# A change to a kernel

A Trainium2 kernel in raw Bass. Each change is traced through the code before it is run; then its result is given, and at the end why.

## The inputs

The reference program's inputs, by name, type and shape:

~~~text
x: float32 [8, 128, 512]
itok_B_2_6: int32 [8]
L0_cond_W_gate: float32 [1376, 512]
L0_cond_W_up: float32 [1376, 512]
L0_cond_W_down: float32 [512, 1376]
L0_cond_A_gate: float32 [1, 16, 16, 512]
L0_cond_B_gate: float32 [1, 16, 1376, 16]
L0_cond_A_up: float32 [1, 16, 16, 512]
L0_cond_B_up: float32 [1, 16, 1376, 16]
L0_cond_A_down: float32 [1, 16, 16, 1376]
L0_cond_B_down: float32 [1, 16, 512, 16]
L0_ffn_weight_q: int32 [512, 512]
L0_ffn_scale: float32 [512, 4]
L0_ffn_zero_point: float32 [512, 4]
L0_ffn_bias: float32 [512]
~~~

## The kernel

This version passes the check below. Parts that the changes do not touch are left out, as marked.

~~~python
from contextlib import ExitStack
import concourse.bass as bass
from concourse import mybir
F32 = mybir.dt.float32
F32R = mybir.dt.float32r
I32 = mybir.dt.int32
ALU = mybir.AluOpType
ACT = mybir.ActivationFunctionType
P = 128
Q = 32
NB, T, H, F, R = 8, 128, 512, 1376, 16
NT = NB * T
HALF = NT // 2
KT = H // P
FB = F // Q
FT = -(-FB // 4)
FQ = FT * Q
F3 = 3 * FQ
LAST = F - F3
NL = LAST // Q
KL = 3 * Q
PAIRS = NB // 2
PT = 2 * T
LORA_SCALE = 0.5
WARM_UPS = 8
PROLOGUE_TILES = 3
def adaln_ffn(nc, x, idx, w_gate, w_up, w_down, a_gate, b_gate, a_up, b_up, a_down, b_down,
# ... lines 28 to 34 left out
    with ExitStack() as ctx:
        size = 212736
        arena = ctx.enter_context(nc.sbuf_tensor("arena", [P, size // 4], F32))
# ... lines 38 to 41 left out
        def room(name, nbytes):
            places[name] = base + top[0]
            top[0] += nbytes
            assert top[0] <= size, (name, top[0])
        def at(name, place, shape, dt=F32, plus=0):
            return nc.alloc_sbuf_tensor_at(name, shape, dt, offset=places[place] + plus)
        room("tokens", 2 * KT * NT * 4)
        room("act", 2 * FT * NT * 4)
        room("wring", 2 * 2 * 2 * KT * P * 4)
        room("wx", 2 * 2 * KT * P * 4)
        room("wy", 2 * KT * P * 4)
        room("temps", 4 * HALF * 4)
        room("by", 2 * FQ * 4 * 4)
        room("bhl", 2 * 2 * P * 4)
        room("sring", 2 * PAIRS * 2 * P * 4)
        room("ady", PAIRS * FQ * 4)
        room("adring", 2 * 2 * P * 4)
        room("tstack", 2 * NT * 4)
        room("wd0", 2 * (FT - 1) * P * 4 + PAIRS * 2 * P * 4)
        room("mask", PT * 4)
        room("sz", 2 * 4 * KT * 4)
        xt_hi = at("xt_hi", "tokens", [P, KT, NT], F32R)
        xt_lo = at("xt_lo", "tokens", [P, KT, NT], F32R, KT * NT * 4)
        dt_hi = at("dt_hi", "tokens", [P, KT, NT], F32R)
        dt_lo = at("dt_lo", "tokens", [P, KT, NT], F32R, KT * NT * 4)
        act_hi = at("act_hi", "act", [P, FT, NT], F32R)
        act_lo = at("act_lo", "act", [P, FT, NT], F32R, FT * NT * 4)
        early = 2 * NT * 4
        x_in = at("x_in", "act", [P, NB, H], F32, early)
        a_in = at("a_in", "act", [P, 2, H], F32, early + 16384)
        w_first = at("w_first", "act", [P, 2, H], F32, early + 20480)
        ad_rows = at("ad_rows", "act", [P, F], F32, early + 24576)
        ident = at("ident", "act", [P, P], F32, early + 30208)
        idx_all = at("idx_all", "act", [P, NB], I32, early + 30720)
        row_off = at("row_off", "act", [P, NB], F32, early + 30752)
        own = at("own", "act", [P, NB], F32, early + 30784)
        row_all = at("row_all", "act", [P, NB], F32, early + 30816)
        row_own = at("row_own", "act", [P, NB], F32, early + 30848)
        row_sum = at("row_sum", "act", [P, 1], F32, early + 30912)
        row_id = at("row_id", "act", [P, 1], mybir.dt.uint32, early + 30880)
        low = FT * NT * 4 + early
        b_in = at("b_in", "act", [P, 2, 2, FB * R], F32, low)
        a_hi = at("a_hi", "act", [P, KT, PAIRS, 2, Q], F32R, low + 11264)
        a_lo = at("a_lo", "act", [P, KT, PAIRS, 2, Q], F32R, low + 11264 + 4096)
        ad_in = at("ad_in", "act", [P, PAIRS, FQ], F32, low + 11264 + 8192)
        w_in = at("w_in", "wx", [P, 2, 2, 4, P])
        w_tr = at("w_tr", "wy", [P, 2, KT, P])
        w_hi = at("w_hi", "wring", [P, 2, 2, KT, P], F32R)
        w_lo = at("w_lo", "wring", [P, 2, 2, KT, P], F32R, 2 * 2 * KT * P * 4)
        silu = at("silu", "temps", [P, 2, HALF])
        actf = at("actf", "temps", [P, 2, HALF], F32, 2 * HALF * 4)
        b_tr = at("b_tr", "by", [P, 2, 4 * FQ])
        b_hi = at("b_hi", "bhl", [P, 2, P], F32R)
        b_lo = at("b_lo", "bhl", [P, 2, P], F32R, 2 * P * 4)
        b_stack = at("b_stack", "sring", [P, 2, PAIRS, 2, P], F32R)
        ad_tr = at("ad_tr", "ady", [P, PAIRS, FT, Q])
        ad_parts = at("ad_parts", "adring", [P, 2, 2, 2, 2, Q], F32R)
        ad_tail = at("ad_tail", "sring", [P, 2, 2, 2, Q], F32R, PAIRS * 2 * P * 4)
        t_stack = at("t_stack", "tstack", [P, 2, NT], F32R)
        bd_tr = at("bd_tr", "tstack", [P, PAIRS, KT, P])
        bd_in = at("bd_in", "wd0", [P, PAIRS, 2, 4, KT * R])
        t_val = at("t_val", "wd0", [P, 2, PT], F32, 8192)
        t_hi = at("t_hi", "wd0", [P, 2, PT], F32R, 8192 + 2048)
        t_lo = at("t_lo", "wd0", [P, 2, PT], F32R, 8192 + 4096)
        mask = at("mask_t", "mask", [P, PT])
        wd_in = at("wd_in", "by", [P, 4, FQ])
        wd_tr = at("wd_tr", "by", [P, FT, P], F32, 4 * FQ * 4)
        part = (FT - 1) * P * 4
        wd_hi = [at(f"wd_hi{s}", p, [P, FT - 1, P], F32R) for s, p in enumerate(("wd0", "wring"))]
        wd_lo = [at(f"wd_lo{s}", p, [P, FT - 1, P], F32R, part) for s, p in enumerate(("wd0", "wring"))]
        wl_hi = [at(f"wl_hi{s}", p, [P, PAIRS, P], F32R, 2 * part) for s, p in enumerate(("wd0", "wring"))]
        wl_lo = [at(f"wl_lo{s}", p, [P, PAIRS, P], F32R, 2 * part + PAIRS * P * 4)
                 for s, p in enumerate(("wd0", "wring"))]
        td_a = [at(f"td_a{h}", p, [P, HALF]) for h, p in enumerate(("wy", "temps"))]
# ... lines 116 to 118 left out
        wq_tr = at("wq_tr", "wy", [P, 2, H])
        wq_hi = at("wq_hi", "tstack", [P, KT, H], F32R)
        wq_lo = at("wq_lo", "sring", [P, KT, H], F32R)
        scale_t = at("scale_t", "sz", [P, 16])
        zero_t = at("zero_t", "sz", [P, 16], F32, 64)
        bias_t = at("bias_t", "bhl", [P, H])
        res = at("res", "wx", [P, 4, H])
        def bank(name):
            return ctx.enter_context(nc.psum_tensor(name, [P, HALF], F32))
        gate_ps = [bank(f"gate_ps{h}") for h in range(2)]
        up_ps = [bank(f"up_ps{h}") for h in range(2)]
        td_ps = [bank(f"td_ps{h}") for h in range(2)]
        down_ps = [bank(f"down_ps{h}") for h in range(2)]
        x_ps = [[up_ps[0], up_ps[1], gate_ps[1], td_ps[0]], [up_ps[1], gate_ps[1]] + td_ps]
        w_ps = [td_ps[1], down_ps[0]]
        a_ps = [down_ps[1], down_ps[0]]
        t_ps = down_ps
        y_ps = gate_ps + up_ps
        def sem(name):
            return ctx.enter_context(nc.semaphore(name))
        x_landed = [sem(f"x_landed{c}") for c in range(4)]
        first_landed = [sem(f"first_landed{g}") for g in range(2)]
        w_landed = [sem(f"w_landed{s}") for s in range(2)]
        up_landed = [sem(f"up_landed{s}") for s in range(2)]
        a_landed = [sem(f"a_landed{g}") for g in range(2)]
        b_landed = sem("b_landed")
        b_up_landed = sem("b_up_landed")
        ad_landed, bd_landed = (sem(n + "_landed") for n in ("ad", "bd"))
        idx_landed = sem("idx_landed")
        rows_made = sem("rows_made")
        wd_landed, wq_landed, sz_landed, bias_landed = (sem(n) for n in ("wd_l", "wq_l", "sz_l", "bias_l"))
        res_landed = [sem(f"res_landed{s}") for s in range(4)]
        out_stored = [sem(f"out_stored{s}") for s in range(4)]
        consts = sem("consts")
        ident_made = sem("ident_made")
        mask_made = sem("mask_made")
        x_tred, x_hied, x_loed = sem("x_tred"), sem("x_hied"), sem("x_loed")
        scratch_set = sem("scratch_set")
        first_tred = sem("first_tred")
        stack_hied, stack_loed = sem("stack_hied"), sem("stack_loed")
        ts_hied, ts_loed = sem("ts_hied"), sem("ts_loed")
        a_tred, a_hied, a_loed = sem("a_tred"), sem("a_hied"), sem("a_loed")
        w_tred, w_hied, w_loed = sem("w_tred"), sem("w_hied"), sem("w_loed")
        ad_moved = sem("ad_moved")
        b_tred, b_hied, b_loed = sem("b_tred"), sem("b_hied"), sem("b_loed")
        ad_tred, ad_hied, ad_loed = sem("ad_tred"), sem("ad_hied"), sem("ad_loed")
        bd_tred = sem("bd_tred")
        t_done, t_hied, t_loed = sem("t_done"), sem("t_hied"), sem("t_loed")
        bank_read = sem("bank_read")
        unit_done = sem("unit_done")
        silu_done, act_done, act_hied, act_loed = (sem(n) for n in ("silu_done", "act_done", "act_hied", "act_loed"))
        td_used = sem("td_used")
        td_done, td_copied, td_summed, td_masked, td_hied, td_loed = (
            sem(n) for n in ("td_done", "td_copied", "td_summed", "td_masked", "td_hied", "td_loed"))
        wd_tred, wd_hied, wd_loed = sem("wd_tred"), sem("wd_hied"), sem("wd_loed")
        down_done, down_hied = sem("down_done"), sem("down_hied")
        wq_zeroed, wq_scaled = sem("wq_zeroed"), sem("wq_scaled")
        wq_tred, wq_hied, wq_loed = sem("wq_tred"), sem("wq_hied"), sem("wq_loed")
        biased = sem("biased")
        y_done, y_added = sem("y_done"), sem("y_added")
        block = ctx.enter_context(nc.Block())
        W_LOAD = 4 * 2 * 16
        W_LAST = 4 * 16
        B_LOAD = 2 * 16
        def peeled(j):
            return j, (j + 1) // 2, j % 2
        def in_loop(i, step):
            first = PROLOGUE_TILES + step
            return i * 2 + first, i + (first + 1) // 2, first % 2
        ROUNDS = (FT - 2 - PROLOGUE_TILES) // 2
        def x_bank(xt, h, c):
            return xt[:, 2 * (c % 2):2 * (c % 2) + 2, h * HALF + c // 2 * PT:h * HALF + (c // 2 + 1) * PT]
        def load_x(eng, c):
            eng.dma_start(x_in[:, 2 * c:2 * c + 2, :], x[2 * c:2 * c + 2].rearrange("b t h -> t b h")
                         ).then_inc(x_landed[c], 16)
        def load_first(eng, g):
            eng.dma_start(w_first[0:KL, g, :], gu_w[g][0:F3, :].rearrange("(m j) h -> m j h", j=FT)[:, 0, :]
                         ).then_inc(first_landed[g], 16)
            eng.dma_start(w_first[KL:P, g, :], gu_w[g][F3:F, :].rearrange("(m j) h -> m j h", j=NL)[:, 0, :]
                         ).then_inc(first_landed[g], 16)
        def load_w(eng, landed, g, j, slot, last=False):
            three = gu_w[g][0:F3, :].rearrange("(a r j) (q c) -> q r a j c", a=3, r=Q, q=4)
            four = gu_w[g][F3:F, :].rearrange("(r j) (q c) -> q r j c", r=Q, q=4)
            for q in range(4):
                rows = slice(q * Q, (q + 1) * Q)
                eng.dma_start(w_in[rows, slot, g, 0:3, :], three[q, :, :, j, :]).then_inc(landed[slot], 16)
                if not last:
                    eng.dma_start(w_in[rows, slot, g, 3, :], four[q, :, j, :]).then_inc(landed[slot], 16)
        def load_ids(eng):
            regs = [eng.alloc_register(f"adapter{b}") for b in range(NB)]
            for b in range(0, NB, 4):
                eng.load(regs[b:b + 4], idx_row[0:1, b:b + 4])
            return [eng.snap(reg, min_val=0, max_val=R - 1) for reg in regs]
        def load_b(eng, landed, g, batches, ids):
            for b in batches:
                rows = slice(b // 2 * Q, (b // 2 + 1) * Q)
                src = gu_b[g][0, ids[b]]
                eng.dma_start(b_in[rows, g, b % 2, 0:3 * FT * R].rearrange("p (q c) -> p q c", q=3),
                              src[0:F3, :].rearrange("(q r j) c -> r q (j c)", q=3, r=Q)).then_inc(landed, 16)
                eng.dma_start(b_in[rows, g, b % 2, 3 * FT * R:FB * R],
                              src[F3:F, :].rearrange("(r j) c -> r (j c)", r=Q)).then_inc(landed, 16)
        @block.sync
        def _(sp):
            load_x(sp, 0)
            load_x(sp, 1)
            load_first(sp, 0)
            load_first(sp, 1)
            ids = load_ids(sp)
            load_b(sp, b_landed, 0, range(NB), ids)
            load_b(sp, b_landed, 1, range(NB // 2, NB), ids)
            load_w(sp, w_landed, 0, 1, 1)
            load_w(sp, w_landed, 1, 1, 1)
            load_w(sp, w_landed, 0, 2, 0)
            def period(tile):
                j, use, slot = tile
                sp.wait_ge(w_tred, j * 2)
                load_w(sp, w_landed, 0, j + 2, slot)
            for j in range(1, PROLOGUE_TILES):
                period(peeled(j))
            with sp.Fori(0, ROUNDS - 1) as i:
                for step in range(2):
                    period(in_loop(i, step))
            period(peeled(FT - 4))
            sp.wait_ge(w_tred, 2 * (FT - 3))
            load_w(sp, w_landed, 0, FT - 1, (FT - 1) % 2, last=True)
            sp.wait_ge(b_loed, FT)
            sp.wait_ge(stack_hied, FT)
            def load_wd(t):
                wd_rows = w_down.rearrange("(q r t) f -> t r q f", q=4, r=Q)[t]
                if t:
                    sp.wait_ge(wd_tred, t)
                for q in range(4):
                    n = FQ if q < 3 else LAST
                    sp.dma_start(wd_in[q * Q:(q + 1) * Q, :, 0:n],
                                 wd_rows[:, :, q * FQ:q * FQ + n]).then_inc(wd_landed, 16)
            load_wd(0)
            load_wd(1)
            sp.wait_ge(td_loed, 2)
            for q in range(4):
                sp.dma_start(wq_int[q * Q:(q + 1) * Q, :, :],
                             wq.rearrange("(b r) (q c) -> q r b c", r=Q, q=4)[q]).then_inc(wq_landed, 16)
            sp.wait_ge(stack_loed, FT)
            sp.dma_start(bias_t[:, :], bias.rearrange("(a n) -> a n", a=1).broadcast_to([P, H])).then_inc(bias_landed, 16)
            def load_res(n):
                if n >= 4:
                    sp.wait_ge(out_stored[n % 4], 16 * (n // 4))
                sp.dma_start(res[:, n % 4, :], x_flat[n * P:(n + 1) * P, :]).then_inc(res_landed[n % 4], 16)
            for n in range(4):
                load_res(n)
            load_wd(2)
            load_wd(3)
            for n in range(NB):
                sp.wait_ge(y_added, n + 1)
                sp.dma_start(out_flat[n * P:(n + 1) * P, :], res[:, n % 4, :]).then_inc(out_stored[n % 4], 16)
                if n + 4 < NB:
                    load_res(n + 4)
            for s in range(4):
                sp.wait_ge(out_stored[s], 16 * (NB // 4))
        @block.gpsimd
        def _(pool):
# ... lines 279 to 298 left out
            for table, dst, landed in ((a_gate, a_in[:, 0, :], a_landed[0]), (a_up, a_in[:, 1, :], a_landed[1]),
                                       (a_down, ad_rows[:, :], ad_landed)):
                pool.indirect_dma_start(
                    out=dst, out_offset=None, in_=table.rearrange("l a r n -> (l a r) n"),
                    in_offset=bass.IndirectOffsetOnAxis(ap=row_id[:, 0:1], axis=0)).then_inc(landed, 16)
            load_b(pool, b_up_landed, 1, range(NB // 2), ids)
            load_w(pool, up_landed, 1, 2, 0)
            def period(tile):
                j, use, slot = tile
                pool.wait_ge(w_tred, j * 2)
                load_w(pool, up_landed, 1, j + 2, slot)
            for j in range(1, PROLOGUE_TILES):
                period(peeled(j))
            for b in range(NB):
# ... lines 313 to 318 left out
            pool.wait_ge(w_tred, 2 * (FT - 3))
            load_w(pool, up_landed, 1, FT - 1, (FT - 1) % 2, last=True)
            for q in range(4):
                for src, dst in ((scale, scale_t), (zero_point, zero_t)):
# ... lines 323 to 329 left out
        def _(act):
            def x_part(h):
                for c in range(4):
                    act.wait_ge(x_tred, 4 * h + c + 1)
                    nc.scalar.copy(x_bank(xt_hi, h, c), x_ps[h][c][:, :].rearrange("p (k t) -> p k t", k=2)
                                   ).then_inc(x_hied, 1)
            def w_part(tile, quads=4):
                j, use, slot = tile
                for g in range(2):
                    act.wait_ge(w_tred, j * 2 + (g - 1))
                    nc.scalar.copy(w_hi[:, slot, g, :, 0:quads * Q], w_tr[:, g, :, 0:quads * Q]).then_inc(w_hied, 1)
            def b_part(tile, quads=4):
                j, use, slot = tile
                m = quads * Q
                src = b_tr[:, :, 0:quads * FQ].rearrange("p g (q j r) -> p g q j r", q=quads, j=FT)[:, :, :, j, :]
                def by_quad(ap):
                    return ap.rearrange("p g (q r) -> p g q r", q=quads)
                nc.scalar.copy(by_quad(b_hi[:, :, 0:m]), src).then_inc(b_hied, 1)
                for p in range(PAIRS):
                    for s in range(2):
                        last = nc.scalar.copy(by_quad(b_stack[s * Q:(s + 1) * Q, slot, p, :, 0:m]),
                                              src[p * Q:(p + 1) * Q])
                last.then_inc(stack_hied, 1)
            def t_part(h):
                act.wait_ge(bank_read, h + 1)
                nc.scalar.copy(t_hi[:, h, :], t_val[:, h, :]).then_inc(t_hied, 1)
                for p in range(2):
                    for g in range(2):
                        last = nc.scalar.copy(t_stack[0:Q, g, h * HALF + p * PT:h * HALF + (p + 1) * PT],
                                              t_val[(2 * p + g) * Q:(2 * p + g + 1) * Q, h, :])
                last.then_inc(ts_hied, 1)
            def ad_part(j, slot, rows=P):
                last = nc.scalar.copy(ad_parts[0:rows, slot, :, :, 0, :],
                                      ad_tr[0:rows, :, j, :].rearrange("p (h a) r -> p h a r", h=2))
                last.then_inc(ad_hied, 1)
            def ad_last():
                act.wait_ge(unit_done, 2 * (FT - 1))
                nc.scalar.copy(ad_tail[0:KL, :, :, 0, :],
                               ad_tr[0:KL, :, FT - 1, :].rearrange("p (h a) r -> p h a r", h=2)).then_inc(ad_hied, 1)
            def evacuate(j, halves=(0, 1)):
                for h in halves:
                    act.wait_ge(unit_done, j * 2 + (h + 1))
                    nc.scalar.activation(silu[:, h, :], gate_ps[h][:, :], ACT.Silu).then_inc(silu_done, 1)
                    act.wait_ge(act_done, j * 2 + (h + 1))
                    nc.scalar.copy(act_hi[:, j, h * HALF:(h + 1) * HALF], actf[:, h, :]).then_inc(act_hied, 1)
            def evacuate_last():
                j = FT - 1
                for h in range(2):
                    act.wait_ge(unit_done, 2 * j + h + 1)
                    nc.scalar.activation(silu[0:KL, h, :], gate_ps[h][0:KL, :], ACT.Silu).then_inc(silu_done, 1)
                    act.wait_ge(act_done, 2 * j + h + 1)
                    nc.scalar.copy(act_hi[0:KL, j, h * HALF:(h + 1) * HALF], actf[0:KL, h, :]).then_inc(act_hied, 1)
            act.wait_ge(scratch_set, 1)
            nc.scalar.activation(silu[0:1, 0, P:P + 1], silu[0:1, 0, 0:1], ACT.Silu)
            act.wait_ge(x_landed[0], 16)
            load_x(act, 2)
            load_x(act, 3)
            x_part(0)
            for g in range(2):
                act.wait_ge(first_tred, g + 1)
                nc.scalar.copy(w_hi[:, 0, g, :, :], w_ps[g][:, :].rearrange("p (k m) -> p k m", k=KT)
                               ).then_inc(w_hied, 1)
            x_part(1)
            for g in range(2):
                act.wait_ge(a_tred, g + 1)
                nc.scalar.copy(a_hi[:, :, :, g, :],
                               a_ps[g][:, :].rearrange("p (k a c) -> p k a c", k=KT, a=PAIRS)).then_inc(a_hied, 1)
            t_part(0)
            act.wait_ge(b_tred, 2)
            b_part(peeled(0))
            t_part(1)
            def period(tile, after, quads=4):
                j, use, slot = tile
                if not isinstance(j, int) or j >= 1:
                    act.wait_ge(unit_done, j * 2)
                w_part(after, quads)
                if isinstance(j, int) and j < 2:
                    evacuate(j, (0,))
                    act.wait_ge(b_tred, 2 * j + 4)
                    b_part(after, quads)
                    if j == 1:
                        act.wait_ge(ad_tred, 1)
                        ad_part(0, 0)
                    evacuate(j, (1,))
                    return
                b_part(after, quads)
                if not isinstance(j, int) or j >= 3:
                    act.wait_ge(td_used, j - 2)
                ad_part(j - 1, 1 - slot)
                evacuate(j)
            for j in range(PROLOGUE_TILES):
                period(peeled(j), peeled(j + 1))
            with act.Fori(0, ROUNDS) as i:
                for step in range(2):
                    period(in_loop(i, step), in_loop(i, step + 1))
            period(peeled(FT - 2), peeled(FT - 1), 3)
            def wd_part(t):
                act.wait_ge(wd_tred, t + 1)
                s = t % 2
                nc.scalar.copy(wl_hi[s][3 * Q:P, :, :], bd_tr[3 * Q:P, :, t, :])
                nc.scalar.copy(wl_hi[s][0:KL, :, :],
                               wd_tr[0:KL, FT - 1:FT, :].broadcast_to([KL, PAIRS, P]))
                nc.scalar.copy(wd_hi[s][:, :, :], wd_tr[:, 0:FT - 1, :]).then_inc(wd_hied, 1)
            act.wait_ge(td_used, FT - 3)
            ad_part(FT - 2, (FT - 2) % 2)
            ad_last()
            wd_part(0)
            evacuate_last()
            for h in range(2):
                act.wait_ge(td_done, h + 1)
                for p in range(2):
                    cols = slice(p * PT, (p + 1) * PT)
                    nc.scalar.copy(td_a[h][3 * Q:P, cols], td_ps[h][2 * p * Q:(2 * p + 1) * Q, cols])
                    last = nc.scalar.copy(td_b[h][3 * Q:P, cols], td_ps[h][(2 * p + 1) * Q:(2 * p + 2) * Q, cols])
                last.then_inc(td_copied, 1)
                act.wait_ge(td_masked, h + 1)
                nc.scalar.copy(act_hi[3 * Q:P, FT - 1, h * HALF:(h + 1) * HALF], td_a[h][3 * Q:P, :]).then_inc(td_hied, 1)
            def down_part(t):
                for h in range(2):
                    act.wait_ge(down_done, 2 * t + h + 1)
                    nc.scalar.copy(dt_hi[:, t, h * HALF:(h + 1) * HALF], down_ps[h][:, :]).then_inc(down_hied, 1)
            for t in range(KT - 1):
                wd_part(t + 1)
                down_part(t)
            for t in range(KT):
                act.wait_ge(wq_tred, t + 1)
                nc.scalar.copy(wq_hi[:, t, :], wq_tr[:, t % 2, :]).then_inc(wq_hied, 1)
            down_part(KT - 1)
        @block.vector
        def _(dve):
            SUB = ALU.subtract
            def x_part(h, banks=range(4)):
                for c in banks:
                    dve.wait_ge(x_hied, 4 * h + c + 1)
                    nc.vector.tensor_tensor(x_bank(xt_lo, h, c), x_ps[h][c][:, :].rearrange("p (k t) -> p k t", k=2),
                                            x_bank(xt_hi, h, c).bitcast(F32), SUB).then_inc(x_loed, 1)
            def w_transpose(tile, quads=4):
                j, use, slot = tile
                w_loads, up_loads = use + slot, use - slot
                if quads == 4:
                    dve.wait_ge(w_landed[slot], w_loads * W_LOAD)
                    if not isinstance(j, int) or j != 1:
                        dve.wait_ge(up_landed[slot], up_loads * W_LOAD)
                else:
                    dve.wait_ge(w_landed[slot], (w_loads - 1) * W_LOAD + W_LAST)
                    dve.wait_ge(up_landed[slot], (up_loads - 1) * W_LOAD + W_LAST)
                for g in range(2):
                    nc.vector.transpose(
                        w_tr[:, g, :, 0:quads * Q].rearrange("p k (a r) -> p a k r", r=Q),
                        w_in[:, slot, g, 0:quads, :].rearrange("p a (r k) -> p a k r", k=KT)).then_inc(w_tred, 1)
            def w_part(tile, quads=4):
                j, use, slot = tile
                for g in range(2):
                    dve.wait_ge(w_hied, j * 2 + (g + 1))
                    m = quads * Q
                    nc.vector.tensor_tensor(w_lo[:, slot, g, :, 0:m], w_tr[:, g, :, 0:m],
                                            w_hi[:, slot, g, :, 0:m].bitcast(F32), SUB).then_inc(w_loed, 1)
            def b_part(tile, quads=4):
                j, use, slot = tile
                dve.wait_ge(b_hied, j + 1)
                m = quads * Q
                src = b_tr[:, :, 0:quads * FQ].rearrange("p g (q j r) -> p g q j r", q=quads, j=FT)[:, :, :, j, :]
                def by_quad(ap):
                    return ap.rearrange("p g (q r) -> p g q r", q=quads)
                nc.vector.tensor_tensor(by_quad(b_lo[:, :, 0:m]), src, by_quad(b_hi[:, :, 0:m]).bitcast(F32),
                                        SUB).then_inc(b_loed, 1)
                dve.wait_ge(b_loed, j + 1)
                for p in range(PAIRS):
                    last = nc.vector.tensor_copy(b_stack[2 * Q:3 * Q, slot, p, :, 0:m],
                                                 b_lo[p * Q:(p + 1) * Q, :, 0:m].bitcast(F32))
                last.then_inc(stack_loed, 1)
            def ad_part(j, slot, rows=P):
                dve.wait_ge(ad_hied, j + 1)
                nc.vector.tensor_tensor(ad_parts[0:rows, slot, :, :, 1, :],
                                        ad_tr[0:rows, :, j, :].rearrange("p (h a) r -> p h a r", h=2),
                                        ad_parts[0:rows, slot, :, :, 0, :].bitcast(F32), SUB).then_inc(ad_loed, 1)
            def evacuate(j, rows=P, halves=(0, 1)):
                for h in halves:
                    dve.wait_ge(silu_done, j * 2 + (h + 1))
                    nc.vector.tensor_tensor(actf[0:rows, h, :], up_ps[h][0:rows, :], silu[0:rows, h, :],
                                            ALU.mult).then_inc(act_done, 1)
                    dve.wait_ge(act_hied, j * 2 + (h + 1))
                    cols = slice(h * HALF, (h + 1) * HALF)
                    nc.vector.tensor_tensor(act_lo[0:rows, j, cols], actf[0:rows, h, :],
                                            act_hi[0:rows, j, cols].bitcast(F32), SUB).then_inc(act_loed, 1)
            def t_mask(h):
                dve.wait_ge(t_done, h + 1)
                for p in range(2):
                    rows = slice(2 * p * Q, 2 * (p + 1) * Q)
                    last = nc.vector.tensor_tensor(t_val[rows, h, :], t_ps[h][rows, p * PT:(p + 1) * PT],
                                                   mask[rows, :], ALU.mult)
                last.then_inc(bank_read, 1)
            def t_part(h):
                dve.wait_ge(bank_read, h + 1)
                for p in range(2):
                    for g in range(2):
                        nc.vector.tensor_copy(t_stack[2 * Q:KL, g, h * HALF + p * PT:h * HALF + (p + 1) * PT],
                                              t_val[(2 * p + g) * Q:(2 * p + g + 1) * Q, h, :])
                dve.wait_ge(t_hied, h + 1)
                nc.vector.tensor_tensor(t_lo[:, h, :], t_val[:, h, :], t_hi[:, h, :].bitcast(F32),
                                        SUB).then_inc(t_loed, 1)
                dve.wait_ge(t_loed, h + 1)
                for p in range(2):
                    for g in range(2):
                        last = nc.vector.tensor_copy(
                            t_stack[Q:2 * Q, g, h * HALF + p * PT:h * HALF + (p + 1) * PT],
                            t_lo[(2 * p + g) * Q:(2 * p + g + 1) * Q, h, :].bitcast(F32))
                last.then_inc(ts_loed, 1)
            def b_transpose(first, step=1):
                for g in range(2):
                    nc.vector.transpose(b_tr[:, g, 0:F].rearrange("p (b r) -> p b r", r=Q)[:, first:FB:step],
                                        b_in[:, g, :, :].rearrange("p e (b c) -> p b e c", c=R)[:, first:FB:step]
                                        ).then_inc(b_tred, 1)
            def ad_move(q):
                n = FQ if q < 3 else LAST
                for p in range(PAIRS):
                    nc.vector.tensor_copy(ad_in[q * Q:(q + 1) * Q, p, 0:n],
                                          ad_rows[p * Q:(p + 1) * Q, q * FQ:q * FQ + n]).then_inc(ad_moved, 1)
            nc.vector.memset(silu[:, 0, 0:P], 0.0).then_inc(scratch_set, 1)
            x_part(0, range(1))
            dve.wait_ge(consts, 8)
            dve.wait_ge(idx_landed, 16)
            nc.vector.scalar_tensor_tensor(out=row_all[:, :], in0=idx_all[:, :], scalar=float(R), in1=row_off[:, :],
                                           op0=ALU.mult, op1=ALU.add).then_inc(rows_made, 1)
            dve.wait_ge(rows_made, 1)
            nc.vector.tensor_tensor(row_own[:, :], row_all[:, :], own[:, :], ALU.mult).then_inc(rows_made, 1)
            dve.wait_ge(rows_made, 2)
            nc.vector.reduce_sum(row_sum[:, 0:1], row_own[:, :], axis=mybir.AxisListType.X).then_inc(rows_made, 1)
            dve.wait_ge(rows_made, 3)
            nc.vector.tensor_copy(row_id[:, 0:1], row_sum[:, 0:1]).then_inc(rows_made, 1)
            x_part(0, range(1, 4))
            for g in range(2):
                dve.wait_ge(w_hied, g + 1)
                nc.vector.tensor_tensor(w_lo[:, 0, g, :, :], w_ps[g][:, :].rearrange("p (k m) -> p k m", k=KT),
                                        w_hi[:, 0, g, :, :].bitcast(F32), SUB).then_inc(w_loed, 1)
            for q in range(1, 4):
                last = nc.vector.tensor_copy(mask[q * Q:(q + 1) * Q, :], mask[0:Q, :])
            last.then_inc(mask_made, 1)
            x_part(1)
            for g in range(2):
                dve.wait_ge(a_hied, g + 1)
                nc.vector.tensor_tensor(a_lo[:, :, :, g, :],
                                        a_ps[g][:, :].rearrange("p (k a c) -> p k a c", k=KT, a=PAIRS),
                                        a_hi[:, :, :, g, :].bitcast(F32), SUB).then_inc(a_loed, 1)
            dve.wait_ge(ad_landed, 16)
            for q in range(3):
                ad_move(q)
            dve.wait_ge(mask_made, 1)
            t_mask(0)
            dve.wait_ge(b_landed, (NB + NB // 2) * B_LOAD)
            dve.wait_ge(b_up_landed, NB // 2 * B_LOAD)
            b_transpose(0, FT)
            t_part(0)
            b_part(peeled(0))
            t_mask(1)
            t_part(1)
            def period(tile, after, quads=4):
                j, use, slot = tile
                w_transpose(after, quads)
                w_part(after, quads)
                if isinstance(j, int) and j == 0:
                    evacuate(j, halves=(0,))
                    b_transpose(1, FT)
                    b_part(after, quads)
                    evacuate(j, halves=(1,))
                    return
                if isinstance(j, int) and j == 1:
                    evacuate(j, halves=(0,))
                    dve.wait_ge(stack_hied, 2)
                    dve.wait_ge(b_loed, 2)
                    b_transpose(2)
                    b_part(after, quads)
                    ad_move(3)
                    dve.wait_ge(ad_moved, 4 * PAIRS)
                    for a in range(PAIRS):
                        nc.vector.transpose(ad_tr[0:KL, a, :, :], ad_in[0:KL, a, :].rearrange("p (r j) -> p j r", j=FT))
                        last = nc.vector.transpose(ad_tr[KL:P, a, 0:NL, :],
                                                   ad_in[KL:P, a, 0:LAST].rearrange("p (r j) -> p j r", j=NL))
                    last.then_inc(ad_tred, 1)
                    ad_part(0, 0)
                    evacuate(j, halves=(1,))
                    return
                b_part(after, quads)
                ad_part(j - 1, 1 - slot)
                evacuate(j)
            for j in range(PROLOGUE_TILES):
                period(peeled(j), peeled(j + 1))
            dve.wait_ge(bd_landed, NB * 16)
            for a in range(PAIRS):
                for t in range(KT):
                    last = nc.vector.transpose(
                        bd_tr[KL:P, a, t, :].rearrange("p (q r) -> p q r", q=4),
                        bd_in[KL:P, a, :, :, t * R:(t + 1) * R].rearrange("p e q c -> p q e c"))
            last.then_inc(bd_tred, 1)
            with dve.Fori(0, ROUNDS) as i:
                for step in range(2):
                    period(in_loop(i, step), in_loop(i, step + 1))
            period(peeled(FT - 2), peeled(FT - 1), 3)
            def wd_transpose(t):
                dve.wait_ge(wd_landed, (t + 1) * 4 * 16)
                if t:
                    dve.wait_ge(wd_loed, t)
                if t == 1:
# ... lines 633 to 635 left out
                for q in range(4):
                    cols = slice(q * Q, (q + 1) * Q)
                    nc.vector.transpose(wd_tr[0:KL, :, cols], wd_in[0:KL, q, :].rearrange("p (r j) -> p j r", j=FT))
                    last = nc.vector.transpose(wd_tr[KL:P, 0:NL, cols],
                                               wd_in[KL:P, q, 0:LAST].rearrange("p (r j) -> p j r", j=NL))
                last.then_inc(wd_tred, 1)
            def wd_part(t):
                s = t % 2
                dve.wait_ge(wd_hied, t + 1)
                nc.vector.tensor_tensor(wl_lo[s][KL:P, :, :], bd_tr[KL:P, :, t, :],
                                        wl_hi[s][KL:P, :, :].bitcast(F32), SUB)
                nc.vector.tensor_tensor(wl_lo[s][0:KL, :, :], wd_tr[0:KL, FT - 1:FT, :].broadcast_to([KL, PAIRS, P]),
                                        wl_hi[s][0:KL, :, :].bitcast(F32), SUB)
                nc.vector.tensor_tensor(wd_lo[s][:, :, :], wd_tr[:, 0:FT - 1, :], wd_hi[s][:, :, :].bitcast(F32),
                                        SUB).then_inc(wd_loed, 1)
            ad_part(FT - 2, (FT - 2) % 2)
            dve.wait_ge(ad_hied, FT)
            nc.vector.tensor_tensor(ad_tail[0:KL, :, :, 1, :],
                                    ad_tr[0:KL, :, FT - 1, :].rearrange("p (h a) r -> p h a r", h=2),
                                    ad_tail[0:KL, :, :, 0, :].bitcast(F32), SUB).then_inc(ad_loed, 1)
            wd_transpose(0)
            wd_part(0)
            evacuate(FT - 1, KL)
            def td_part(h):
                dve.wait_ge(td_copied, h + 1)
                nc.vector.tensor_tensor(td_a[h][KL:P, :], td_a[h][KL:P, :], td_b[h][KL:P, :], ALU.add).then_inc(td_summed, 1)
                dve.wait_ge(td_summed, h + 1)
                for p in range(2):
                    cols = slice(p * PT, (p + 1) * PT)
                    last = nc.vector.tensor_tensor(td_a[h][KL:P, cols], td_a[h][KL:P, cols], mask[KL:P, :], ALU.mult)
                last.then_inc(td_masked, 1)
                dve.wait_ge(td_hied, h + 1)
                cols = slice(h * HALF, (h + 1) * HALF)
                nc.vector.tensor_tensor(act_lo[KL:P, FT - 1, cols], td_a[h][KL:P, :],
                                        act_hi[KL:P, FT - 1, cols].bitcast(F32), SUB).then_inc(td_loed, 1)
            def down_part(t):
                for h in range(2):
                    dve.wait_ge(down_hied, 2 * t + h + 1)
                    cols = slice(h * HALF, (h + 1) * HALF)
                    nc.vector.tensor_tensor(dt_lo[:, t, cols], down_ps[h][:, :], dt_hi[:, t, cols].bitcast(F32),
                                            SUB).then_inc(bank_read, 1)
# ... lines 677 to 705 left out
        def _(pe):
            mm = nc.tensor.matmul
            def project_t(h):
                pe.wait_ge(x_loed, KT * (h + 1))
                pe.wait_ge(a_loed, 2)
                cols = slice(h * HALF, (h + 1) * HALF)
                n = 0
                for w, v in ((a_hi, xt_hi), (a_hi, xt_lo), (a_lo, xt_hi)):
                    for k in range(KT):
                        last = mm(t_ps[h][:, :], w[:, k, 2 * h:2 * h + 2, :, :], v[:, k, cols],
                                  start=n == 0, stop=n == 3 * KT - 1)
                        n += 1
                last.then_inc(t_done, 1)
            products = [(w, v, k) for w, v in ((w_hi, xt_hi), (w_hi, xt_lo), (w_lo, xt_hi)) for k in range(KT)]
            def weights(tile, h, m=P, gates=(0, 1)):
                j, use, slot = tile
                first = isinstance(j, int) and j == 0
                if first:
                    pe.wait_ge(x_hied, KT * (h + 1))
                    if h == 1 or gates[0] == 1:
                        pe.wait_ge(x_loed, KT * (h + 1))
                else:
                    pe.wait_ge(act_done, j * 2 + (h - 1))
                for g in gates:
                    ps = (gate_ps[h], up_ps[h])[g]
                    pe.wait_ge(w_hied, j * 2 + (g + 1))
                    for n, (w, v, k) in enumerate(products[:-1]):
                        if first and n == KT:
                            pe.wait_ge(x_loed, KT * (h + 1))
                        if n == 2 * KT:
# ... lines 736 to 738 left out
            def adapters(tile, h, m=P):
                j, use, slot = tile
                pe.wait_ge(stack_hied, j + 1)
                pe.wait_ge(stack_loed, j + 1)
                pe.wait_ge(ts_hied, h + 1)
# ... lines 744 to 753 left out
            def project_act(j, w, h, rows=P, first=False, last_tile=False):
                pe.wait_ge(act_loed, j * 2 + (h + 1))
                pe.wait_ge(ad_loed, j + 1)
                cols = slice(h * HALF, (h + 1) * HALF)
                w = w[0:rows, h, :, :, :]
                mm(td_ps[h][:, :], w, act_hi[0:rows, j, cols], start=first, stop=False, skip_group_check=True)
                last = mm(td_ps[h][:, :], w, act_lo[0:rows, j, cols], start=False, stop=last_tile,
                          skip_group_check=True)
                if last_tile:
                    last.then_inc(td_done, 1)
                elif h == 1:
                    last.then_inc(td_used, 1)
            def transpose(ps, c, rows):
                return nc.tensor.transpose(ps[:, c * P:(c + 1) * P], rows, ident[:, :])
            def tile_of(ap, k):
                return ap.rearrange("p (m k) -> p k m", k=KT)[:, k]
            def transpose_x(h):
                for c in range(4):
                    if c % 2 == 0:
                        pe.wait_ge(x_landed[2 * h + c // 2], 16)
                    for k in range(2):
                        for b in range(2):
                            last = transpose(x_ps[h][c], 2 * k + b,
                                             tile_of(x_in[:, h * NB // 2 + c // 2 * 2 + b, :], 2 * (c % 2) + k))
                    last.then_inc(x_tred, 1)
# ... lines 779 to 811 left out
            with pe.Fori(0, ROUNDS) as i:
                for step in range(2):
                    tile = in_loop(i, step)
                    for h in range(2):
                        weights(tile, h)
                        adapters(tile, h)
                        project_act(i * 2 + (PROLOGUE_TILES + step - 2), ad_parts[:, tile[2]], h)
            for h in range(2):
                weights(peeled(FT - 2), h)
# ... lines 821 to 862 left out
_INS = ['x', 'itok_B_2_6', 'L0_cond_W_gate', 'L0_cond_W_up', 'L0_cond_W_down', 'L0_cond_A_gate', 'L0_cond_B_gate',
        'L0_cond_A_up', 'L0_cond_B_up', 'L0_cond_A_down', 'L0_cond_B_down', 'L0_ffn_weight_q', 'L0_ffn_scale',
        'L0_ffn_zero_point', 'L0_ffn_bias']
_OUT = ((NB, T, H), 'float32')
def kernel(**inputs):
# ... lines 868 to 873 left out
    for name in _INS:
        a = _np.ascontiguousarray(inputs[name])
        arrays[f"in_{name}"] = a
        args.append(nc.dram_tensor(f"in_{name}", a.shape, _mybir.dt.from_np(a.dtype), kind="ExternalInput").ap())
    out = nc.dram_tensor("out_y", _OUT[0], _mybir.dt.from_np(_np.dtype(_OUT[1])), kind="ExternalOutput").ap()
    adaln_ffn(nc, *args, out)
    r = _run(nc, [arrays], core_ids=[0])
    return r.results[0]["out_y"]
~~~

## The check

Each version is built for the chip and then run in the instruction-level simulator with its race detector on. The run must end, and the outputs must be finite and agree with the reference within bounds. A version can fail by a data race, a semaphore race, a deadlock, NaN or inf, wrong values, a read of memory that it has not written, or a refusal by the build. The simulator fills memory that was never written with NaN and refuses most reads of bytes that still belong to an earlier tile. The race detector takes semaphore waits and drains, with what follows from them, as order. Queue order serves between TensorE's matmuls and transposes, except in the row-tile case below; on another engine it does not order a compute instruction's write after an earlier compute instruction's read, whatever the distance. It also counts as data races, when nothing orders them, two engines on one PSUM bank and 32-partition quadrant, reads included; two matmuls from different row tiles of one tiling mode into one bank and quadrant; and two Pool instructions in which different Q7 cores both read or both write the same 16 partitions, the cores being counted from each operand's start partition. A wait on an engine's compute instruction covers its earlier compute instructions. Most reads of SBUF or PSUM bytes last written under another tensor's name are refused, padding included.

## Change 1, to the kernel above

~~~diff
--- before.py
+++ after.py
@@ -139,6 +139,7 @@
         x_landed = [sem(f"x_landed{c}") for c in range(4)]
         first_landed = [sem(f"first_landed{g}") for g in range(2)]
         w_landed = [sem(f"w_landed{s}") for s in range(2)]
+        second_landed = [sem("second_landed")] * 2
         up_landed = [sem(f"up_landed{s}") for s in range(2)]
         a_landed = [sem(f"a_landed{g}") for g in range(2)]
         b_landed = sem("b_landed")
@@ -170,6 +171,7 @@
         td_used = sem("td_used")
         td_done, td_copied, td_summed, td_masked, td_hied, td_loed = (
             sem(n) for n in ("td_done", "td_copied", "td_summed", "td_masked", "td_hied", "td_loed"))
+        ad_copied = sem("ad_copied")
         wd_tred, wd_hied, wd_loed = sem("wd_tred"), sem("wd_hied"), sem("wd_loed")
         down_done, down_hied = sem("down_done"), sem("down_hied")
         wq_zeroed, wq_scaled = sem("wq_zeroed"), sem("wq_scaled")
@@ -227,7 +229,7 @@
             load_b(sp, b_landed, 0, range(NB), ids)
             load_b(sp, b_landed, 1, range(NB // 2, NB), ids)
             load_w(sp, w_landed, 0, 1, 1)
-            load_w(sp, w_landed, 1, 1, 1)
+            load_w(sp, second_landed, 1, 1, 1)
             load_w(sp, w_landed, 0, 2, 0)
             def period(tile):
                 j, use, slot = tile
@@ -394,6 +396,13 @@
                 act.wait_ge(a_tred, g + 1)
                 nc.scalar.copy(a_hi[:, :, :, g, :],
                                a_ps[g][:, :].rearrange("p (k a c) -> p k a c", k=KT, a=PAIRS)).then_inc(a_hied, 1)
+            act.wait_ge(ad_landed, 16)
+            for q in range(2, 4):
+                n = FQ if q < 3 else LAST
+                for p in range(PAIRS):
+                    last = nc.scalar.copy(ad_in[q * Q:(q + 1) * Q, p, 0:n],
+                                          ad_rows[p * Q:(p + 1) * Q, q * FQ:q * FQ + n])
+            last.then_inc(ad_copied, 1)
             t_part(0)
             act.wait_ge(b_tred, 2)
             b_part(peeled(0))
@@ -403,18 +412,18 @@
                 if not isinstance(j, int) or j >= 1:
                     act.wait_ge(unit_done, j * 2)
                 w_part(after, quads)
-                if isinstance(j, int) and j < 2:
+                if isinstance(j, int) and j < PROLOGUE_TILES:
                     evacuate(j, (0,))
                     act.wait_ge(b_tred, 2 * j + 4)
                     b_part(after, quads)
-                    if j == 1:
+                    if j == PROLOGUE_TILES - 1:
                         act.wait_ge(ad_tred, 1)
                         ad_part(0, 0)
+                        ad_part(1, 1)
                     evacuate(j, (1,))
                     return
                 b_part(after, quads)
-                if not isinstance(j, int) or j >= 3:
-                    act.wait_ge(td_used, j - 2)
+                act.wait_ge(td_used, j - 2)
                 ad_part(j - 1, 1 - slot)
                 evacuate(j)
             for j in range(PROLOGUE_TILES):
@@ -465,15 +474,14 @@
                                             x_bank(xt_hi, h, c).bitcast(F32), SUB).then_inc(x_loed, 1)
             def w_transpose(tile, quads=4):
                 j, use, slot = tile
-                w_loads, up_loads = use + slot, use - slot
-                if quads == 4:
-                    dve.wait_ge(w_landed[slot], w_loads * W_LOAD)
-                    if not isinstance(j, int) or j != 1:
-                        dve.wait_ge(up_landed[slot], up_loads * W_LOAD)
-                else:
-                    dve.wait_ge(w_landed[slot], (w_loads - 1) * W_LOAD + W_LAST)
-                    dve.wait_ge(up_landed[slot], (up_loads - 1) * W_LOAD + W_LAST)
+                last = W_LOAD if quads == 4 else W_LAST
                 for g in range(2):
+                    if g == 0:
+                        dve.wait_ge(w_landed[slot], (use - 1) * W_LOAD + last)
+                    elif isinstance(j, int) and j == 1:
+                        dve.wait_ge(second_landed[slot], W_LOAD)
+                    else:
+                        dve.wait_ge(up_landed[slot], (use - slot - 1) * W_LOAD + last)
                     nc.vector.transpose(
                         w_tr[:, g, :, 0:quads * Q].rearrange("p k (a r) -> p a k r", r=Q),
                         w_in[:, slot, g, 0:quads, :].rearrange("p a (r k) -> p a k r", k=KT)).then_inc(w_tred, 1)
@@ -572,7 +580,7 @@
                                         a_ps[g][:, :].rearrange("p (k a c) -> p k a c", k=KT, a=PAIRS),
                                         a_hi[:, :, :, g, :].bitcast(F32), SUB).then_inc(a_loed, 1)
             dve.wait_ge(ad_landed, 16)
-            for q in range(3):
+            for q in range(2):
                 ad_move(q)
             dve.wait_ge(mask_made, 1)
             t_mask(0)
@@ -587,26 +595,26 @@
                 j, use, slot = tile
                 w_transpose(after, quads)
                 w_part(after, quads)
-                if isinstance(j, int) and j == 0:
+                if isinstance(j, int) and j < PROLOGUE_TILES:
                     evacuate(j, halves=(0,))
-                    b_transpose(1, FT)
+                    if j < PROLOGUE_TILES - 1:
+                        b_transpose(j + 1, FT)
+                    else:
+                        dve.wait_ge(stack_hied, j + 1)
+                        dve.wait_ge(b_loed, j + 1)
+                        b_transpose(j + 1)
                     b_part(after, quads)
-                    evacuate(j, halves=(1,))
-                    return
-                if isinstance(j, int) and j == 1:
-                    evacuate(j, halves=(0,))
-                    dve.wait_ge(stack_hied, 2)
-                    dve.wait_ge(b_loed, 2)
-                    b_transpose(2)
-                    b_part(after, quads)
-                    ad_move(3)
-                    dve.wait_ge(ad_moved, 4 * PAIRS)
-                    for a in range(PAIRS):
-                        nc.vector.transpose(ad_tr[0:KL, a, :, :], ad_in[0:KL, a, :].rearrange("p (r j) -> p j r", j=FT))
-                        last = nc.vector.transpose(ad_tr[KL:P, a, 0:NL, :],
-                                                   ad_in[KL:P, a, 0:LAST].rearrange("p (r j) -> p j r", j=NL))
-                    last.then_inc(ad_tred, 1)
-                    ad_part(0, 0)
+                    if j == PROLOGUE_TILES - 1:
+                        dve.wait_ge(ad_moved, 2 * PAIRS)
+                        dve.wait_ge(ad_copied, 1)
+                        for a in range(PAIRS):
+                            nc.vector.transpose(ad_tr[0:KL, a, :, :],
+                                                ad_in[0:KL, a, :].rearrange("p (r j) -> p j r", j=FT))
+                            last = nc.vector.transpose(ad_tr[KL:P, a, 0:NL, :],
+                                                       ad_in[KL:P, a, 0:LAST].rearrange("p (r j) -> p j r", j=NL))
+                        last.then_inc(ad_tred, 1)
+                        ad_part(0, 0)
+                        ad_part(1, 1)
                     evacuate(j, halves=(1,))
                     return
                 b_part(after, quads)
~~~

### Trace

1. The hunks in order.
 - `second_landed`: one new semaphore, named twice in a list.
 - `ad_copied`: a new semaphore.
 - SP: tile 1's up-projection load moves from `w_landed[1]` to `second_landed`.
 - ACT prologue: copies `ad_rows` to `ad_in` for q = 2, 3, then increments `ad_copied`.
 - ACT `period`: the half-split branch now covers j < 3. `ad_part(0, 0)` and `ad_part(1, 1)` both run at j = 2, and the `td_used` wait loses its condition.
 - DVE `w_transpose`: one wait per gate, with new counts.
 - DVE prologue: `ad_move` for q = 0, 1 only.
 - DVE `period`: the strided `b_transpose` runs at j = 0 and 1. The full one moves from j = 1 to j = 2, along with the `ad_tr` transposes.

2. Constants: FB = 43, FT = 11, FQ = 352, F3 = 1056, LAST = 320, NL = 10, KL = 96, ROUNDS = 3.

3. Do the new weight-load counts match? W_LOAD = 128 and W_LAST = 64.
 - Tile 1 (use 1, slot 1): `w_landed[1]` now receives only the gate load, and the wait is (1-1)*128+128 = 128. The up half waits `second_landed[1]` >= 128, which its eight DMAs supply.
 - Tile 2 (use 1, slot 0): `w_landed[0]` is 128, and `up_landed[0]` waits (1-0-1)*128+128 = 128, from Pool's `load_w(pool, up_landed, 1, 2, 0)`.
 - Tile 3 (use 2, slot 1): `w_landed[1]` 256; `up_landed[1]` (2-1-1)*128+128 = 128, Pool's first slot-1 load.
 - Tile 10 (use 5, slot 0): gate 4*128+64 = 576, after tiles 2, 4, 6, 8 at 128 each and 64 for the last. The up count is the same.

 In a slot each next load follows `wait_ge(w_tred, j * 2)`, so no later increments can fill an earlier wait. The counts close.

4. Are the ACT copies into `ad_in` legal and ordered? Source rows start at p*32 and destination rows at 64 or 96, with 32 rows each. `act.wait_ge(ad_landed, 16)` orders them after the gather. Writes under the name `ad_in` cover q = 2 with 352 columns and q = 3 with 320; the transposes read `ad_in[KL:P, a, 0:LAST]`, so 320 suffices. DVE waits `ad_moved` >= 2*4 = 8, which is two quads of four pairs, and `ad_copied` >= 1. The single increment sits on the last copy, and a wait on it covers the earlier ones. This closes.

5. Does ACT waiting for `ad_landed` before `t_part(0)` make a cycle? The gather needs `row_id`, which DVE makes after `x_part(0, range(1))`. That needs only ACT's first copy of `x_part(0)`, which comes earlier. No cycle is visible.

6. The `b_tred` counts: DVE adds 2 in the prologue and 2 at each of j = 0, 1, 2, giving 2, 4, 6, 8. ACT waits 2*j+4 = 4, 6, 8. `b_transpose(1, FT)` and `b_transpose(2, FT)` write blocks 1, 12, 23, 34 and 2, 13, 24, 35, which tiles 1 and 2 read. `b_transpose(3)` rewrites blocks 3 to 42, among them blocks of tiles 0 to 2. Its waits `stack_hied` >= 3 and `b_loed` >= 3 cover the readers of tiles 0, 1, 2. On `b_tr` this closes.

7. The source of `b_transpose(3)` is `b_in`, which shares the `act` room. Does the delay to j = 2 let an activation tile reach it?
 - `act_lo` starts at FT*NT*4 = 45056 bytes in `act`, with 4096 bytes per tile. Tile 2 starts at 45056 + 8192 = 53248.
 - `b_in` starts at `low` = FT*NT*4 + early = 45056 + 8192 = 53248, and holds 2*2*688*4 = 11008 bytes.

 So `act_lo[:, 2, 0:512]`, bytes 53248 to 55296, lies exactly over the first 512 elements of `b_in[:, 0, 0, :]`.

8. DVE's order in `period(peeled(2), peeled(3))`: `w_transpose(3)`, `w_part(3)`, then `evacuate(j, halves=(0,))`. That writes `act_lo[0:rows, j, cols]` with j = 2, cols 0 to 511, on all 128 partitions. Then come the waits `stack_hied` >= 3 and `b_loed` >= 3, then `b_transpose(3)`, which reads `b_in[:, g, :, :]` for blocks 3 to 42. With R = 16, g = 0, e = 0 this takes elements 48 to 687, and elements 48 to 511 have just been overwritten.

9. Could the old order have had the same overlap? There `b_transpose(2)` ran at j = 1 after `evacuate(1, halves=(0,))`, which writes `act_lo` tile 1 at 49152 to 51200, below 53248. Tile 2 was written only afterwards. The overlap is new.

10. Does any wait order the `act_lo` write before the `b_in` read? The write increments `act_loed`, and DVE never waits on that there. `stack_hied` reaches 3 from ACT's `b_part` of tile 2, in ACT's period 1. `b_loed` reaches 3 from DVE's own `b_part` of tile 2, also in period 1. Both precede the write, so neither covers it. The two are neighbouring DVE datapath instructions. The Trainium skill's Vector engine page says the pipeline flush does not make a same-engine read after write safe without a semaphore. The detector takes waits and drains as order, so the pair is an unordered write and read of the same bytes.

11. The same read would also meet bytes last written under `act_lo`, which the simulator refuses. Were both checks absent, LoRA B values for later tiles would be activations, giving wrong values.

12. Does the second half race too? `evacuate(2, halves=(1,))` writes `act_lo` bytes 55296 to 57344, over `b_in` bytes read by `b_transpose(3)`. Its wait `silu_done` >= 6 follows ACT's `wait_ge(b_tred, 8)`, so that write comes after the reads. It is ordered.

13. `ad_part` on ACT: at j = 2 slots 0 and 1 are filled for the first time. At j = 3 slot 0 is refilled after `td_used` >= 1, and at j = 4 slot 1 after 2. PE's prologue is left out; no printed line contradicts these counts.

14. Ranking: the overlap in steps 7 to 10 occurs on every run, since it is fixed by DVE's program order and by addresses. One instruction, `b_transpose(3)` with g = 0, meets both the unordered access and the foreign-name bytes. The race is expected to be reported as the read is issued right behind the write; the refusal for stale bytes is the close alternative. The forecast is a failure, most likely as a data race.

Verdict before the run: it fails with a data race (chance of passing: 3 in 100).

### Result

The version failed with a data race.

~~~text
RaceCondition: Single-core race (core 0)
READ(b_in_67) without proper synchronization with prior op WRITE(act_lo_54) which is DVE instruction #93, but this READ is only synchronized with DVE instructions through #92.
Prior Instruction I-1295 : DVE TensorTensor wait:S[act_hied]>=5 out=[dt.float32r@act_lo_54_set+2048:[[11264, 128], [1, 512]]] in=[dt.float32@actf_76_set:[[1024, 128], [1, 512]], dt.float32@act_hi_53_set+2048:[[11264, 128], [1, 512]]] op=AluOpType.subtract  update:S[act_loed]++1
Current Instruction I-1298 : DVE StreamTranspose wait:S[b_loed]>=3 out=[dt.float32@b_tr_77_set+96:[[2816, 128], [1, 1280]]] in=[dt.float32@b_in_67_set+48:[[2752, 128], [16, 40], [688, 2], [1, 16]]]  update:S[b_tred]++1
~~~

## Trying a fix

Steps 7 to 10 found this: I-1295, DVE instruction 93, waiting for `act_hied` >= 5, is tile 2's first-half `act_lo` write. I-1298 is `b_transpose(3)` with g = 0, reading `b_in` from element 48, ordered only through instruction 92.

~~~diff
--- before.py
+++ after.py
@@ -597,11 +597,11 @@
                 w_part(after, quads)
                 if isinstance(j, int) and j < PROLOGUE_TILES:
+                    if j == PROLOGUE_TILES - 1:
+                        dve.wait_ge(stack_hied, j + 1)
+                        dve.wait_ge(b_loed, j + 1)
+                        b_transpose(j + 1)
                     evacuate(j, halves=(0,))
                     if j < PROLOGUE_TILES - 1:
                         b_transpose(j + 1, FT)
-                    else:
-                        dve.wait_ge(stack_hied, j + 1)
-                        dve.wait_ge(b_loed, j + 1)
-                        b_transpose(j + 1)
                     b_part(after, quads)
                     if j == PROLOGUE_TILES - 1:
~~~

At j = 2 `b_transpose(3)` now reads `b_in` before `evacuate`. The `act_lo` write waits for `act_hied` >= 5, which follows `act_done` >= 5, issued after both transposes, so the write is ordered after the reads. `stack_hied` and `b_loed` reach 3 in period 1, so no cycle appears, and `b_tred` still reaches 8. The left-out PE prologue, where `project_act` for tile 0 likely stands, is the main remaining risk. Chance of passing: 87 in 100.

The patched version passed the check.

The run confirms that the reads of `b_in` now precede the `act_lo` write in order; the patched version was not run on a chip. The patch cures the fault and keeps the rest of the change. It gives up running tile 2's first-half evacuation ahead of the full transposes. Running them at j = 1 again would also do, but would take back that part. The forecast's remark on the PE prologue guessed at left-out lines.

## Why change 1 failed

The rule is about lifetime: each read of `b_in` has to come, in order, before the `act_lo` write that takes the bytes it reads. Before the change the last such read ran at j = 1, ahead of tile 2. A wait added between the write and the late read would have ordered them, but the bytes read would still be the low parts of activations, last written under `act_lo`, a read which the simulator refuses.

A chip would be harmed too: in program order the low parts of tile 2's activations are written before the transposes read, so gate B factors of the even batches for later tiles are wrong, and no added wait cures that. The code settles this; no chip run was made.

The trace in hindsight. The forecast of a data race was right, and steps 7 to 10 decided it: the shared base address, DVE's program order and the two waits that fall short all hold. The load counts of step 3 and the `b_tred` values of step 6 recount. Step 11's refusal for stale bytes and wrong values were not seen, since the race was reported first; the wrong values would be the low parts in `act_lo`, not the activations that the step names. Step 12's order through `b_tred` >= 8 also holds for the failing version. Step 13 rested partly on PE's left-out prologue, and step 5 on left-out Pool lines. The patched version keeps the ACT copies and both `ad_part` calls and passes, which settles those doubts for the simulator.

To carry over. When a change moves a read of a staging buffer to a later loop trip, recompute the byte range of every tensor sharing its room and check which writes now come before that read.
